# A change to a kernel

A Trainium2 kernel in raw Bass. Each change is traced through the code before it is run; then its result is given, and at the end why.

## The inputs

From the reference program:

~~~python
kernel_name = 'mk_lm_tower_d1_tok_ids1024_r4_df337a'
~~~

The reference program's inputs, by name, type and shape:

~~~text
x: int32 [8, 512]
L0_tok_weight: float32 [8000, 256]
L0_attn_w_aq: float32 [256, 8, 128]
L0_attn_w_ak: float32 [256, 8, 128]
L0_attn_w_av: float32 [256, 8, 128]
L0_attn_w_ao: float32 [8, 128, 256]
L0_ffn_Wr: float32 [256, 8]
L0_ffn_W1: float32 [8, 256, 1024]
L0_ffn_b1: float32 [8, 1024]
L0_ffn_W2: float32 [8, 1024, 256]
L0_ffn_b2: float32 [8, 256]
~~~

## The kernel

This version passes the check below. Parts that the changes do not touch are left out, as marked.

~~~python
import concourse.bass as bass
from concourse import mybir
from concourse.alu_op_type import AluOpType as ALU
from contextlib import ExitStack
F32 = mybir.dt.float32
F32R = mybir.dt.float32r
BF16 = mybir.dt.bfloat16
I32 = mybir.dt.int32
ACT = mybir.ActivationFunctionType
AX = mybir.AxisListType
P = 128
B, T, M = 8, 512, 256
H, D = 8, 128
VOCAB = 8000
N = B * T
TB = T // P
KT = M // P
NB = N // P
E, DI, TOPK = 8, 1024, 1024
# ... lines 20 to 22 left out
ROW_AT = {ib: k for k, (ib, _, _, _) in enumerate(ROWS)}
P_COLS = sum((ib + 1) * P for ib in range(TB))
PT_COL = {0: 0, 1: 512, 2: 896, 3: 1152}
# ... lines 26 to 32 stand in the diff
            return ctx.enter_context(nc.sbuf_tensor(name, shape, dt))
        def sem(name):
            return ctx.enter_context(nc.semaphore(name))
        w_qkv = {k: [sb(f"w{k}_{p}", [P, KT, H * D], F32R) for p in ("hi", "lo")] for k in "qkv"}
        w_o = [sb(f"wo_{p}", [P, H, M], F32R) for p in ("hi", "lo")]
# ... lines 38 to 47 left out
        mean_var = sb("mean_var", [P, TB, 2])
# ... lines 49 to 52 left out
        xT = [sb(f"xT_{p}", [P, KT, T], F32R) for p in ("hi", "lo")]
        q_cos, q_sin = sb("q_cos", [P, T]), sb("q_sin", [P, T])
        k_cos, k_sin = sb("k_cos", [P, T]), sb("k_sin", [P, T])
        qT = [sb(f"qT_{p}", [P, 2, T], F32R) for p in ("hi", "lo")]
# ... lines 57 to 63 stand in the diff
        pT = [sb(f"pT_{p}", [P, P_COLS], F32R) for p in ("hi", "lo")]
        oT = [sb(f"oT_{p}", [P, T], F32R) for p in ("hi", "lo")]
# ... lines 66 to 77 stand in the diff
            if isinstance(count, int) and count <= 0:
                return
            eng.wait_ge(s[name], count)
        def alone(eng):
            eng.sem_inc(s["apart"], 1)
        def batches(eng, body):
            body(0, range(8), lambda h: h >= 0)
            with eng.Fori(1, B - 1) as b:
# ... lines 86 to 94 stand in the diff
        def _(sp):
            sp.dma_start(ids[:], a["ids"][0]).then_inc(s["ids_in"], 16)
            sp.dma_start(ident[:], a["ident"][:, :]).then_inc(s["tables_in"], 16)
            sp.dma_start(mask_f, a["mask"][:, :]).then_inc(s["tables_in"], 16)
            sp.dma_start(rope_k[:], a["rope"][:, :, :]).then_inc(s["tables_in"], 16)
            for k in "qkv":
                if k == "v":
                    sp.wait_ge(s["emb_in"], 16 * TB)
                sp.dma_start(wraw[k], wsrc[k]).then_inc(s[f"w{k}_in"], 16)
# ... lines 104 to 116 stand in the diff
                after(sp, "r_evac", b)
                after(sp, "emb_in", (b + 1) * 16 * TB)
                sp.dma_start(emb_res[:], emb[:]).then_inc(s["res_in"], 16)
                if len(slots) == H:
                    sp.dma_start(ids[:], a["ids"][b + 1]).then_inc(s["ids_in"], 16)
# ... lines 122 to 127 stand in the diff
            nc.gpsimd.memset(neg_half[:], -0.5).then_inc(s["consts"], 1)
            def gather(b, blocks):
# ... lines 130 to 145 left out
            def rsqrt2(b):
                after(pool, "aggr2_done", b + 1)
                alone(pool)
                nc.gpsimd.tensor_scalar(rstd2[:], mean_var2[:, :, 1], EPS, None, ALU.add)\
                    .then_inc(s["var2_eps"], 1)
                after(pool, "var2_eps", b + 1)
                nc.gpsimd.tensor_tensor(rstd2[:], rstd2[:], neg_half[:], ALU.pow)\
                    .then_inc(s["rstd2_done"], 1)
            def norm(b, h, ks):
                alone(pool)
                for k in ks:
                    ib, _, _, col = ROWS[k]
                    pr = prob[:, h % 2, col:col + (ib + 1) * P]
                    nc.gpsimd.tensor_scalar(pr, pr, row_inv[:, h % 2, k:k + 1], 1.0,
                                            ALU.mult, ALU.mult).then_inc(s["norm_done"], 1)
            def add(b, h, x):
# ... lines 162 to 164 left out
                nc.gpsimd.tensor_tensor(cos[:], cos[:], sin[:], ALU.add).then_inc(s[f"{x}_add"], 1)
            def low(b, h, x):
# ... lines 167 to 169 left out
                nc.gpsimd.tensor_tensor(out[1][:, h % 2, :], cos[:], out[0][:, h % 2, :].bitcast(F32),
                                        ALU.subtract).then_inc(s[f"{x}_lo"], 1)
# ... lines 172 to 174 left out
            def body(b, slots, ok):
                for h in slots:
                    n = b * H + h
                    live = ok(h) and h < H
                    if live:
                        add(b, h, "q")
                    if ok(h - 2):
                        after(pool, "inv_done", 2 * (n - 2) + 2)
                        norm(b, h - 2, [3])
                    if live:
                        low(b, h, "q")
                        add(b, h, "k")
                        low(b, h, "k")
                    if len(slots) == H and h in (3, 4, 5):
                        gather(b + 1, [h - 3])
                    if len(slots) == H and h == 6:
                        rsqrt(b + 1)
                    if ok(h - 1):
                        after(pool, "inv_done", 2 * (n - 1) + 1)
                        norm(b, h - 1, [0, 1, 2])
                    if len(slots) == H and h == 5:
                        gather(b + 1, [3])
                    if h == 4 and not (isinstance(b, int) and b == 0):
                        rsqrt2(b - 1)
            batches(pool, body)
        @block.scalar
        def _(act):
            def hi_of(out, in_, name):
                nc.scalar.activation(out, in_, ACT.Copy).then_inc(s[name], 1)
            act.wait_ge(s["tables_in"], 48)
            nc.scalar.activation(ident_bf[:], ident[:], ACT.Copy).then_inc(s["w_hi"], 1)
            nc.scalar.activation(mask_bf[:], mask_f, ACT.Copy).then_inc(s["w_hi"], 1)
            nc.scalar.activation(rope_q[:], rope_k[:], ACT.Copy, scale=-1.0 / D)\
                .then_inc(s["w_hi"], 1)
            def xt(b):
                for kt in range(KT):
                    after(act, "xt_tr", KT * b + kt + 1)
                    hi_of(xT[0][:, kt, :], proj_ps[kt][:], "xt_hi")
            def exp(b, h, k):
# ... lines 214 to 219 stand in the diff
                                     bias=row_min[:, h % 2, k:k + 1], scale=-1.0,
                                     accum_out=row_sum[:, h % 2, k:k + 1]).then_inc(s["exp_done"], 1)
# ... lines 222 to 228 left out
            def qk_high(b, h, x):
                n = b * H + h
                cos, out = (q_cos, qT) if x == "q" else (k_cos, kT)
# ... lines 232 to 234 left out
            def v_high(b, h, i):
                t = V_SLOT[h][i]
# ... lines 237 to 242 stand in the diff
            xt(0)
            act.wait_ge(s["wv_in"], 16)
            hi_of(w_qkv["v"][0][:], wraw["v"], "w_hi")
            act.wait_ge(s["wo_in"], 16)
            hi_of(w_o[0][:], wraw_o, "w_hi")
            def body(b, slots, ok):
# ... lines 249 to 258 stand in the diff
                        t_high(b, h - 2, 0)
                    if ok(h - 1):
                        exp(b, h - 1, 0)
                    if live:
                        for i in range(len(V_SLOT[h])):
                            v_high(b, h, i)
                    if len(slots) == H and h == 7:
                        xt(b + 1)
                    if live:
                        qk_high(b, h, "k")
                    if ok(h - 1):
                        exp(b, h - 1, 1)
                    if ok(h - 2):
                        t_high(b, h - 2, 1)
                    if ok(h - 1):
                        exp(b, h - 1, 2)
                    if ok(h - 2):
                        t_high(b, h - 2, 2)
                    if ok(h - 1):
                        exp(b, h - 1, 3)
            batches(act, body)
        @block.vector
        def _(dve):
            def low_of(out, in_, hi, name):
                nc.vector.tensor_tensor(out, in_, hi.bitcast(F32), ALU.subtract)\
                    .then_inc(s[name], 1)
            def stats_of(b, blocks):
                after(dve, "emb_in", (b + 1) * 16 * TB)
                for tb in blocks:
                    nc.vector.bn_stats(stats[:, tb, :], emb[:, tb, :]).then_inc(s["stats_done"], 1)
# ... lines 289 to 322 left out
            def minimum(b, h, k):
                n = b * H + h
                ib, bk, pc, _ = ROWS[k]
                nc.vector.tensor_reduce(row_min[:, h % 2, k:k + 1], s_ps[bk][:, pc:pc + (ib + 1) * P],
                                        AX.X, ALU.min).then_inc(s["s_min"], 1)
# ... lines 328 to 340 left out
            def stats2_of(b, blocks):
# ... lines 342 to 344 left out
                last.then_inc(s["stats2_done"], 1)
            def aggregate2(b):
                after(dve, "stats2_done", 2 * b + 2)
                alone(dve)
                for tb in range(TB):
                    last = nc.vector.bn_aggr(mean_var2[:, tb, :], stats2[:, tb, :])
# ... lines 351 to 361 stand in the diff
                if isinstance(b, int) and b == 0 or h >= H:
                    return
# ... lines 364 to 377 left out
            def body(b, slots, ok):
# ... lines 379 to 435 left out
        def _(pe):
# ... lines 437 to 443 left out
            def xt(b):
                after(pe, "xn_ready", b + 1)
                for kt in range(KT):
                    after(pe, "k_rope" if kt else "q_rope", b * H)
                    for tb in range(TB):
                        last = nc.tensor.transpose(proj_ps[kt][:, tb * P:(tb + 1) * P],
                                                   xn[:, tb, kt * P:(kt + 1) * P], ident[:])
                    last.then_inc(s["xt_tr"], 1)
            def project(b, h, x):
                n = b * H + h
                ps = proj_ps[0 if x == "q" else 1]
                if h == 0:
                    after(pe, "xt_lo", KT * (b + 1))
                elif x == "q":
                    after(pe, "v_lo", 2 * TB * b + V_SLOT[h - 1][-1] + 1)
                elif h == 1:
# ... lines 460 to 465 stand in the diff
            def values(b, h, i):
                n = b * H + h
                g, jb = divmod(V_SLOT[h][i], TB)
                after(pe, "k_rope" if i else "q_rope", n + 1)
                products(proj_ps[i][:], [([t[:, kt, jb * P:(jb + 1) * P] for t in xT],
                                          [w[:, kt, g * 512:(g + 1) * 512] for w in w_qkv["v"]])
                                         for kt in range(KT)]).then_inc(s["v_proj"], 1)
# ... lines 473 to 508 left out
            def output(b, h, half):
# ... lines 510 to 512 left out
                if isinstance(b, int) and b == 0 and h == 0:
                    pe.wait_ge(s["w_lo"], 4)
                if hh == 0:
                    after(pe, "r_evac", b if h >= 0 else b - 1)
                for ib in (2 * half, 2 * half + 1):
                    last = products(r_ps[half][:, (ib % 2) * M:(ib % 2 + 1) * M],
                                    [([x[:, ib * P:(ib + 1) * P] for x in oT],
                                      [w[:, hh, :] for w in w_o])],
                                    start=hh == 0 and ib % 2 == 0,
# ... lines 522 to 528 stand in the diff
                    n = b * H + h
                    live = ok(h) and h < H
                    if live:
                        if isinstance(b, int) and b == 0 and h == 0:
                            pe.wait_ge(s["w_lo"], 1)
                        project(b, h, "q")
# ... lines 535 to 540 stand in the diff
                        after(pe, "norm_done", TB * (n - 2) + 2)
                        turn(b, h - 2, 0)
                    if ok(h - 1):
                        after(pe, "q_lo", n)
                        after(pe, "k_lo", n)
                        after(pe, "exp_done", TB * (n - 1))
                        scores(b, h - 1, [0])
                        after(pe, "exp_done", TB * (n - 2) + 3)
                        scores(b, h - 1, [1, 2])
                    if live:
                        if isinstance(b, int) and b == 0 and h == 0:
                            pe.wait_ge(s["w_lo"], 3)
                        for i in range(len(V_SLOT[h])):
                            values(b, h, i)
                    if len(slots) == H and h == 7:
                        xt(b + 1)
                    if ok(h - 3):
                        output(b, h - 3, 0)
                    if ok(h - 2):
                        after(pe, "norm_done", TB * (n - 2) + 4)
                        turn(b, h - 2, 1)
                    if ok(h - 3):
                        output(b, h - 3, 1)
                    if ok(h - 1):
                        after(pe, "exp_done", TB * (n - 1) + 1)
# ... lines 566 to 606 stand in the diff
        def _(pool):
            nc.gpsimd.memset(neg_half[:], -0.5).then_inc(s["r_const"], 1)
            pool.wait_ge(s["r_const"], 1)
            pool.wait_ge(s["r_aggr"], 1)
            nc.gpsimd.tensor_scalar(rstd[:], mean_var[:, :, 1], EPS, None, ALU.add)\
                .then_inc(s["r_eps"], 1)
            pool.wait_ge(s["r_eps"], 1)
            nc.gpsimd.tensor_tensor(rstd[:], rstd[:], neg_half[:], ALU.pow)\
                .then_inc(s["r_rstd"], 1)
        @block.vector
        def _(dve):
            step = [0]
            def chained(ins):
# ... lines 620 to 716 stand in the diff
        step_bits = sb("step_bits", [P, 3, EH], I32)
        step_f = sb("step_f", [P, EH])
# ... lines 719 to 735 left out
        blk_i = sb("blk_i", [P, NB], I32)
        blk_no = sb("blk_no", [P, NB], BF16)
        tok_i = sb("tok_i", [P, 1], I32)
        tok_no = sb("tok_no", [P, 1])
        hot_a = sb("hot_a", [P, NB, LIST_A], BF16)
        hot_b = sb("hot_b", [P, NB, 3, LIST_A], BF16)
# ... lines 742 to 751 stand in the diff
        got = [sb(f"got{i}", [P, CH, ROW]) for i in range(2)]
        gate = [sb(f"gate{i}", [P, CH]) for i in range(2)]
        xT = [[sb(f"e_xT{i}{p}", [P, KT, TOPK], F32R) for p in ("hi", "lo")] for i in range(2)]
        hid = sb("hid", [P, 2, HALF])
        hT = [sb(f"hT_{p}", [P, 4, HALF], F32R) for p in ("hi", "lo")]
        y = [sb(f"y{i}", [P, TB, M]) for i in range(2)]
# ... lines 758 to 765 stand in the diff
        def after(eng, name, count):
            if isinstance(count, int) and count <= 0:
                return
            eng.wait_ge(s[name], count)
        def alone(eng):
            eng.sem_inc(s["e_apart"], 1)
# ... lines 772 to 775 left out
        def experts(eng, body):
            for i in range(2):
                body(i, i, True)
            with eng.Fori(1, E // 2 - 1) as j:
                for i in range(2):
                    body(j * 2 + i, i, True)
            for i in range(2):
                body(E - 2 + i, i, i == 0)
        def wide(x):
# ... lines 785 to 793 stand in the diff
                after(sp, "w_lo2", 2 * e)
                sp.dma_start(raw1[:], a["w1"][e].rearrange("(t p) n -> p t n", p=P))\
# ... lines 796 to 802 stand in the diff
        @block.gpsimd
        def _(pool):
            nc.gpsimd.iota(iota_i[:], [[1, LIST_A]], base=0, channel_multiplier=0)\
                .then_inc(s["c_const"], 1)
            nc.gpsimd.iota(blk_i[:], [[1, NB]], base=0, channel_multiplier=0)\
                .then_inc(s["c_const"], 1)
            nc.gpsimd.iota(tok_i[:], [[1, 1]], base=0, channel_multiplier=1)\
                .then_inc(s["c_const"], 1)
            nc.gpsimd.memset(all_ones[:], 1.0).then_inc(s["c_const"], 1)
            nc.gpsimd.memset(least[:], 0).then_inc(s["c_const"], 1)
            nc.gpsimd.memset(step_f[:], float(1 << 28)).then_inc(s["c_const"], 1)
            for k in range(3):
                nc.gpsimd.memset(step_bits[:, k, :], (k + 1) << 28).then_inc(s["c_const"], 1)
# ... lines 816 to 824 left out
            def add(e, i, half):
# ... lines 826 to 829 left out
                for c in range(TB):
                    nc.gpsimd.tensor_scalar(y[half][:, c, :], y[half][:, c, :],
                                            gate[i][:, TB * half + c:TB * half + c + 1], 1.0,
                                            ALU.mult, ALU.mult).then_inc(s["y_gated"], 1)
# ... lines 834 to 844 left out
            pool.wait_ge(s["score_out"], 16)
            gather(0, 0)
            def body(e, i, more):
                if not (isinstance(e, int) and e == 0):
                    add(e - 1, 1 - i, 1)
                if more:
                    gather(e + 1, 1 - i)
                add(e, i, 0)
# ... lines 853 to 855 left out
        def _(dve):
            step = [0]
            def chained(ins):
                step[0] += 1
                ins.then_inc(s["c_step"], 1)
                dve.wait_ge(s["c_step"], step[0])
            dve.wait_ge(s["c_const"], 9)
# ... lines 863 to 865 left out
            dve.wait_ge(s["turned"], 1)
            nc.vector.tensor_copy(scoreT[:].rearrange("p g t -> p (g t)"), x_ps[:, 0:EH * P])
            dve.wait_ge(s["c_in"], 32)
            chained(nc.vector.tensor_copy(groups[:], groups_f[:]))
            dve.wait_ge(s["b1_tr"], 1)
            nc.vector.tensor_copy(b1[:], l_ps[:, 0:E * DT]).then_inc(s["b1_ready"], 1)
            with dve.Fori(0, ITERATIONS) as r:
# ... lines 873 to 884 left out
                last.then_inc(s["counted"], 1)
                nc.vector.tensor_scalar(step_bits[:], step_bits[:], 2, None,
                                        ALU.logical_shift_right)
                dve.wait_ge(s["totalled"], r + 1)
# ... lines 889 to 908 left out
            def ranks(marks, k):
                dve.wait_ge(s["ranked"], k)
# ... lines 911 to 915 left out
            mark(above, ALU.is_gt).then_inc(s["counted"], 1)
            dve.wait_ge(s["totalled"], ITERATIONS + 1)
            chained(nc.vector.tensor_scalar(need[:], l_ps[:, 0:EH], -1.0, float(TOPK),
                                            ALU.mult, ALU.add))
            mark(equal, ALU.is_equal).then_inc(s["marked"], 1)
# ... lines 921 to 927 left out
            with nc.allow_low_precision(reason="counts up to 128 are exact in bfloat16"):
                nc.vector.tensor_reduce(count_bf[:, 0, :], chosen[:], AX.X, ALU.add)\
                    .then_inc(s["marked"], 1)
            ranks(chosen, 2)
            nc.vector.scalar_tensor_tensor(rank[:], chosen[:], -4.0 * TOPK, rank[:],
                                           ALU.mult, ALU.add).then_inc(s["marked"], 1)
            dve.wait_ge(s["turned"], 2)
# ... lines 935 to 941 left out
            def one_hots(e):
# ... lines 943 to 953 left out
                nc.vector.tensor_tensor(hot_b[:, :, 2, :], hot_b[:, :, 0, :],
                                        blk_no[:].unsqueeze(2).to_broadcast([P, NB, LIST_A]),
                                        ALU.mult).then_inc(s["hot_ready"], 1)
            def write_list(e, i):
# ... lines 958 to 960 left out
                nc.vector.tensor_copy(list_tok[:], l_ps[0:LIST_A, 0:LIST_A]).then_inc(s["l_chain"], 1)
# ... lines 962 to 978 left out
            def first_bias(e, i):
                after(dve, "b1_ready", e + 1)
                after(dve, "h_hi", STEPS * (e - 1))
                nc.vector.tensor_scalar(b1_e[i][:], b1[:, bass.ds(e * DT, DT)], 1.0, None, ALU.mult)\
                    .then_inc(s["b1_ready"], 1)
# ... lines 984 to 990 left out
            def xt_low(e, i, f):
                g, kt = divmod(f, 2)
# ... lines 993 to 1005 left out
            dve.wait_ge(s["b2_in"], 16)
# ... lines 1007 to 1013 left out
            def body(e, i, more):
                for t in range(STEPS):
                    k = e * STEPS + t
                    if more and t >= 12:
                        xt_low(e + 1, 1 - i, t - 12)
                    if more and t == 15:
                        gates(e + 1, 1 - i)
                    if isinstance(e, int) and e == 0 and t in (3, 4):
                        xt_low(0, 0, t - 1)
                    if isinstance(e, int) and e == 0 and t == 4:
                        gates(0, 0)
                    after(dve, "h_hi", k + 1)
                    low(hT[1][:, t % RING, :], hid[:, t % 2, :],
                        hT[0][:, t % RING, :], "h_lo")
                    if t == LAG and not (isinstance(e, int) and e == 0):
                        results(e - 1, 1)
                    if t == DT + LAG:
                        results(e, 0)
                    if more:
                        if t == 0:
                            one_hots(e + 1)
                        if t == 5:
                            write_list(e + 1, 1 - i)
                            first_bias(e + 1, 1 - i)
                        if t in (6, 8):
                            split_weights(e + 1, 1 - i, (t - 6) // 2)
# ... lines 1040 to 1042 left out
        def _(act):
            def hi_of(out, in_, name):
                nc.scalar.activation(out, in_, ACT.Copy).then_inc(s[name], 1)
# ... lines 1046 to 1050 left out
            def xt_high(e, i, f):
                g, kt = divmod(f, 2)
# ... lines 1053 to 1059 left out
            def body(e, i, more):
                after(act, "b1_ready", e + 2)
                for t in range(STEPS):
                    k = e * STEPS + t
                    if more and t >= 12:
                        xt_high(e + 1, 1 - i, t - 12)
                    if isinstance(e, int) and e == 0 and t in (3, 4):
                        xt_high(0, 0, t - 1)
                    bias = b1_e[i][:, t % DT:t % DT + 1]
                    after(act, "up_done", k + 1)
                    after(act, "h_lo", k - 1)
                    nc.scalar.activation(hid[:, t % 2, :], up_ps[t % 2][:], ACT.Gelu, bias=bias)
                    after(act, "down_done", k - (RING - 1))
                    nc.scalar.activation(hT[0][:, t % RING, :], up_ps[t % 2][:], ACT.Gelu,
                                         bias=bias).then_inc(s["h_hi"], 1)
                    if more:
                        if t in (5, 7):
                            split_weights(e + 1, 1 - i, (t - 5) // 2)
            experts(act, body)
        @block.tensor
        def _(pe):
            PARTS = [(0, 0), (0, 1), (1, 0)]
            def turn_halves(out, in_):
                for g in range(EH):
                    last = nc.tensor.transpose(out[:, g * P:(g + 1) * P], in_[:, g, :], ident[:])
                last.then_inc(s["turned"], 1)
            def total(which, out):
# ... lines 1087 to 1090 left out
            pe.wait_ge(s["c_in"], 32)
            nc.tensor.transpose(l_ps[:, 0:E * DT], b1_rows[:], ident[0:E * DT, 0:E * DT])\
                .then_inc(s["b1_tr"], 1)
            pe.wait_ge(s["b1_ready"], 1)
            with pe.Fori(0, ITERATIONS) as r:
                pe.wait_ge(s["counted"], r + 1)
                total(0, l_ps[:, 0:3 * EH]).then_inc(s["totalled"], 1)
            pe.wait_ge(s["counted"], ITERATIONS + 1)
            total(0, l_ps[:, 0:EH]).then_inc(s["totalled"], 1)
            for k in range(2):
                pe.wait_ge(s["marked"], k + 1)
                total(1, l_ps[:, 0:EH]).then_inc(s["ranked"], 1)
            pe.wait_ge(s["marked"], 3)
            turn_halves(x_ps, rank)
            def write_list(e):
# ... lines 1106 to 1111 left out
                last.then_inc(s["listed"], 1)
            def turn(e, i, f):
                g, kt = divmod(f, 2)
# ... lines 1115 to 1119 left out
                last.then_inc(s["e_xt_tr"], 1)
            def up(e, i, t):
# ... lines 1122 to 1130 left out
                last.then_inc(s["up_done"], 1)
            def down(e, i, t):
# ... lines 1133 to 1144 left out
                last.then_inc(s["down_done"], 1)
# ... lines 1146 to 1148 left out
            def body(e, i, more):
                for t in range(STEPS):
                    if t == 0:
                        after(pe, "e_xt_lo", 4 * e + 2)
                        after(pe, "w_lo2", 2 * e + 2)
                    if t == DT:
                        after(pe, "e_xt_lo", 4 * e + 4)
                    up(e, i, t)
                    if t >= LAG:
                        down(e, i, t - LAG)
                    elif not (isinstance(e, int) and e == 0):
                        down(e - 1, 1 - i, STEPS + t - LAG)
                    if more and t == 2:
                        write_list(e + 1)
                    if more and 11 <= t < 15:
                        turn(e + 1, 1 - i, t - 11)
                    if isinstance(e, int) and e == 0 and t in (2, 3):
                        turn(0, 0, t)
            experts(pe, body)
            for t in range(LAG):
                down(E - 1, 1, STEPS + t - LAG)
def build(nc, a):
    ctx = ExitStack()
    with ctx:
        def sb(name, shape):
# ... lines 1174 to 1186 stand in the diff
    import concourse.bacc as bacc
    from concourse.bass_utils import run_bass_kernel_spmd
# ... lines 1189 to 1211 left out
    a["rows"] = nc.dram_tensor("routed_rows", (N, ROW), F32, kind="Internal").ap()
# ... lines 1213 to 1215 left out
~~~

## The check

Each version is built for the chip and then run in the instruction-level simulator with its race detector on. The run must end, and the outputs must be finite and agree with the reference within bounds. A version can fail by a data race, a semaphore race, a deadlock, NaN or inf, wrong values, a read of memory that it has not written, or a refusal by the build. The simulator fills memory that was never written with NaN and refuses most reads of bytes that still belong to an earlier tile.

## Change 1, to the kernel above

~~~diff
--- before.py
+++ after.py
@@ -26,7 +26,7 @@
 T_FILLS = [([(2, 2), (2, 3), (3, 3)], 896), ([(0, 0), (0, 1), (0, 2), (0, 3)], 0),
            ([(1, 1), (1, 2), (1, 3)], 512)]
 V_SLOT = {0: [0, 1], 1: [2], 2: [3], 3: [4], 4: [5], 5: [6], 6: [7], 7: []}
-def build_attention(nc, a, ident, h2, x2, wr, shared):
+def build_attention(nc, a, ident, h2, x2_pair, x2, x2T, wr, logit, early, shared):
     ctx = ExitStack()
     with ctx:
         def sb(name, shape, dt=F32):
@@ -57,7 +57,7 @@
         kT = [sb(f"kT_{p}", [P, 2, T], F32R) for p in ("hi", "lo")]
         v = [sb(f"v_{p}", [P, 2 * TB, 4 * D], F32R) for p in ("hi", "lo")]
         prob = sb("prob", [P, 2, P_COLS])
-        mask_f = prob[:, 0, 0:P]
+        mask_f = k_cos[:, 0:P]
         row_min = sb("row_min", [P, 2, TB])
         row_sum = sb("row_sum", [P, 2, TB])
         row_inv = sb("row_inv", [P, 2, TB])
@@ -66,12 +66,13 @@
         bank = [ctx.enter_context(nc.psum_tensor(f"bank{i}", [P, 512], F32)) for i in range(8)]
         proj_ps, s_ps, r_ps = bank[0:2], bank[2:4], bank[6:8]
         o_ps, t_ps = bank[4], [bank[5], bank[4], bank[5]]
+        l_ps = bank[5][:, 3 * P:3 * P + TB * E]
         names = """wq_in wk_in wv_in wo_in tables_in w_hi w_lo consts
             ids_in emb_in res_in stats_done aggr_done var_eps rstd_done xn_ready xt_tr xt_hi xt_lo
             q_proj k_proj v_proj q_rope k_rope q_add k_add q_hi k_hi q_lo k_lo v_hi v_lo
             s_done s_min exp_done inv_done norm_done t_done t_hi t_lo o_done o_hi o_lo
             out_done r_evac
-            stats2_done aggr2_done var2_eps rstd2_done apart""".split()
+            stats2_done aggr2_done var2_eps rstd2_done apart x2_tr x2_copied l_done l_kept""".split()
         s = {n: sem(n) for n in names} | shared
         block = ctx.enter_context(nc.Block())
         def after(eng, name, count):
@@ -86,9 +87,11 @@
                 body(b, range(8), lambda h: True)
             body(B - 1, range(11), lambda h: h < H)
         wsrc = {k: a[f"w{k}"].rearrange("(t p) n -> p t n", p=P) for k in "qkv"}
-        wraw = {k: x2[:, 8 * i:8 * i + 8, :].rearrange("p (t g) m -> p t (g m)", t=KT)
-                for i, k in enumerate("qkv")}
-        wraw_o = x2[:, 24:32, :]
+        wraw = {"q": early["raw1"][:],
+                "k": early["raw2"][:].rearrange("p (t g) m -> p t (g m)", t=KT),
+                "v": x2_pair[:].rearrange("p t n -> p (t n)").rearrange("p (t n) -> p t n", t=KT)}
+        wraw_o = prob[:].rearrange("p i c -> p (i c)")[:, 0:H * M]\
+            .rearrange("p (h m) -> p h m", h=H)
         out_b = a["out"].rearrange("(b p) m -> p b m", p=P)
         rows_b = a["rows"].rearrange("(b p) m -> p b m", p=P)
         @block.sync
@@ -104,13 +107,15 @@
             sp.dma_start(wraw_o, a["wo"].rearrange("h d m -> d h m")).then_inc(s["wo_in"], 16)
             sp.dma_start(wr[:], a["wr"].rearrange("(t p) e -> p t e", p=P))\
                 .then_inc(s["wr_in"], 16)
+            sp.dma_start(early["groups_f"][:], a["groups"][:, :, :]).then_inc(s["c_in"], 16)
+            sp.dma_start(early["b1_rows"][:], a["b1"].rearrange("e (t p) -> (e t) p", p=P))\
+                .then_inc(s["c_in"], 16)
             def store_h2(b):
                 after(sp, "r_evac", b + 1)
                 sp.dma_start(out_b[:, bass.ds(b * TB, TB), :], h2[:]).then_inc(s["h2_out"], 16)
             def store_x2(b):
                 after(sp, "x2_ready", TB * (b + 1))
-                sp.dma_start(rows_b[:, bass.ds(b * TB, TB), 0:M], x2[:, bass.ds(b * TB, TB), :])\
-                    .then_inc(s["x2_out"], 16)
+                sp.dma_start(rows_b[:, bass.ds(b * TB, TB), 0:M], x2).then_inc(s["x2_out"], 16)
             def body(b, slots, ok):
                 if not (isinstance(b, int) and b == 0):
                     store_h2(b - 1)
@@ -122,6 +127,10 @@
                 if not (isinstance(b, int) and b == 0):
                     store_x2(b - 1)
             batches(sp, body)
+            sp.dma_start(early["raw1"][:], a["w1"][0].rearrange("(t p) n -> p t n", p=P))\
+                .then_inc(s["raw_in"], 16)
+            sp.dma_start(early["raw2"][:], a["w2"][0].rearrange("(t p) m -> p t m", p=P))\
+                .then_inc(s["raw_in"], 16)
             store_h2(B - 1)
         @block.gpsimd
         def _(pool):
@@ -214,6 +223,8 @@
                 n = b * H + h
                 ib, bk, pc, col = ROWS[k]
                 w = (ib + 1) * P
+                if isinstance(b, int) and b == 0 and h == 0 and k == 0:
+                    act.wait_ge(s["w_lo"], 4)
                 after(act, "s_min", TB * n + (1, 3, 3, 4)[k])
                 after(act, "t_done", 3 * (n - 2) + 3)
                 nc.scalar.activation(prob[:, h % 2, col:col + w], s_ps[bk][:, pc:pc + w], ACT.Exp,
@@ -237,6 +248,16 @@
                 after(act, "v_proj", 2 * TB * b + t + 1)
                 after(act, "o_done", (b - 1) * H + 4 * (t // TB) + 4)
                 hi_of(v[0][:, t, :], proj_ps[i][:], "v_hi")
+            def x2_copy(b, kt):
+                after(act, "x2_tr", KT * b + kt + 1)
+                after(act, "l_done", b)
+                nc.scalar.activation(x2T[:, kt, :], proj_ps[1][:], ACT.Copy)\
+                    .then_inc(s["x2_copied"], 1)
+            def keep_logits(b):
+                after(act, "l_done", b + 1)
+                nc.scalar.activation(
+                    logit[:, bass.ds(b * TB, TB), :],
+                    l_ps.rearrange("p (t e) -> p t e", e=E), ACT.Copy).then_inc(s["l_kept"], 1)
             for k in "qk":
                 act.wait_ge(s[f"w{k}_in"], 16)
                 hi_of(w_qkv[k][0][:], wraw[k], "w_hi")
@@ -249,10 +270,14 @@
                 for h in slots:
                     n = b * H + h
                     live = ok(h) and h < H
+                    if h in (6, 7) and not (isinstance(b, int) and b == 0):
+                        x2_copy(b - 1, h - 6)
                     if ok(h - 3):
                         after(act, "o_done", n - 3 + 1)
                         after(act, "out_done", n - 3)
                         hi_of(oT[0][:], o_ps[:], "o_hi")
+                    if h == 7 and not (isinstance(b, int) and b == 0):
+                        keep_logits(b - 1)
                     if live:
                         qk_high(b, h, "q")
                     if ok(h - 2):
@@ -351,11 +376,11 @@
                 last.then_inc(s["aggr2_done"], 1)
             def normalise2(b, blocks):
                 after(dve, "rstd2_done", b + 1)
-                if isinstance(b, int) and b == 0:
-                    dve.wait_ge(s["w_lo"], 4)
+                after(dve, "x2_out", 16 * b)
+                after(dve, "x2_tr", KT * b)
                 for tb in blocks:
                     nc.vector.tensor_scalar(
-                        x2[:, bass.ds(b * TB + tb, 1), :].rearrange("p o m -> p (o m)"),
+                        x2[:, tb, :],
                         h2[:, tb, :], mean_var2[:, tb, 0:1], rstd2[:, tb:tb + 1],
                         ALU.subtract, ALU.mult).then_inc(s["x2_ready"], 1)
             def layernorm2(b, h, half):
@@ -460,6 +485,8 @@
                     after(pe, "v_lo", 2 * TB * b + 2)
                 else:
                     after(pe, "k_rope", n)
+                    if h in (6, 7) and not (isinstance(b, int) and b == 0):
+                        after(pe, "x2_copied", KT * (b - 1) + h - 5)
                 products(ps[:], [([w[:, kt, h * D:(h + 1) * D] for w in w_qkv[x]],
                                   [t[:, kt, :] for t in xT]) for kt in range(KT)])\
                     .then_inc(s[f"{x}_proj"], 1)
@@ -522,7 +549,25 @@
                                     stop=hh == H - 1 and ib % 2 == 1)
                 if half:
                     last.then_inc(s["out_done"], 1)
+            def x2_turn(b, kt, n):
+                after(pe, "x2_ready", TB * (b + 1))
+                after(pe, "k_rope", n + 1)
+                for tb in range(TB):
+                    last = nc.tensor.transpose(proj_ps[1][:, tb * P:(tb + 1) * P],
+                                               x2[:, tb, kt * P:(kt + 1) * P], ident[:])
+                last.then_inc(s["x2_tr"], 1)
+            def logits(b):
+                after(pe, "x2_copied", KT * (b + 1))
+                after(pe, "l_kept", b)
+                for tb in range(TB):
+                    for kt in range(KT):
+                        last = nc.tensor.matmul(l_ps[:, tb * E:(tb + 1) * E],
+                                                x2T[:, kt, tb * P:(tb + 1) * P], wr[:, kt, :],
+                                                start=tb == 0 and kt == 0,
+                                                stop=tb == TB - 1 and kt == KT - 1)
+                last.then_inc(s["l_done"], 1)
             pe.wait_ge(s["tables_in"], 48)
+            pe.wait_ge(s["wr_in"], 16)
             xt(0)
             def body(b, slots, ok):
                 for h in slots:
@@ -535,6 +580,8 @@
                         if isinstance(b, int) and b == 0 and h == 0:
                             pe.wait_ge(s["w_lo"], 2)
                         project(b, h, "k")
+                    if h == 7 and not (isinstance(b, int) and b == 0):
+                        logits(b - 1)
                     if ok(h - 3):
                         weigh(b, h - 3)
                     if ok(h - 2):
@@ -566,41 +613,36 @@
                         scores(b, h - 1, [3])
                     if ok(h - 2):
                         turn(b, h - 2, 2)
+                    if h in (5, 6) and not (isinstance(b, int) and b == 0):
+                        x2_turn(b - 1, h - 5, n)
             batches(pe, body)
 LIST_A = 32
 CH = TOPK // P
 HALF = 512
 DT = DI // P
 ROW = M + E
-def build_router(nc, a, ident, h2, x2, wr, score, score_rows, shared):
+def build_router(nc, a, ident, h2, x2, x2T, wr, logit, score, score_rows, shared):
     ctx = ExitStack()
     with ctx:
         def sb(name, shape, dt=F32):
             return ctx.enter_context(nc.sbuf_tensor(name, shape, dt))
-        NG = NB // TB
-        xT = sb("r_xT", [P, 2, KT, TB * P])
-        lT = sb("r_lT", [E, 2, TB * P])
+        OLD = NB - TB
         top = sb("r_top", [P, NB])
         total = sb("r_total", [P, NB])
-        logit = sb("r_logit", [P, NB, E])
         stats, mean_var = sb("r_stats", [P, TB, 6]), sb("r_mean_var", [P, TB, 2])
         rstd, neg_half = sb("r_rstd", [P, TB]), sb("r_neg_half", [P, TB])
-        x_ps = [[ctx.enter_context(nc.psum_tensor(f"rx{i}{kt}", [P, TB * P], F32))
-                 for kt in range(KT)] for i in range(2)]
-        lT_ps = [ctx.enter_context(nc.psum_tensor(f"r_lT_ps{i}", [E, TB * P], F32))
-                 for i in range(2)]
-        l_ps = ctx.enter_context(nc.psum_tensor("r_logits", [P, NB, E], F32))
-        names = "r_tr r_copy0 r_copy1 r_logitsT r_lT r_logits_done r_step r_exp r_score r_const r_aggr r_eps r_rstd".split()
+        x_ps = [ctx.enter_context(nc.psum_tensor(f"rx{kt}", [P, TB * P], F32)) for kt in range(KT)]
+        l_ps = ctx.enter_context(nc.psum_tensor("r_logits", [P, TB, E], F32))
+        names = "r_tr r_copy0 r_copy1 r_logits_done r_step r_sub r_exp r_score r_const r_aggr r_eps r_rstd".split()
         s = {n: ctx.enter_context(nc.semaphore(n)) for n in names} | shared
         block = ctx.enter_context(nc.Block())
+        rows_b = a["rows"].rearrange("(b p) m -> p b m", p=P)
         @block.sync
         def _(sp):
             sp.wait_ge(s["x2_ready"], NB)
-            sp.dma_start(a["rows"].rearrange("(b p) m -> p b m", p=P)[:, NB - TB:NB, 0:M],
-                         x2[:, NB - TB:NB, :]).then_inc(s["x2_out"], 16)
-            sp.wait_ge(s["r_score"], 1)
-            sp.dma_start(a["rows"].rearrange("(b p) m -> p b m", p=P)[:, :, M:ROW],
-                         score_rows[:]).then_inc(s["score_out"], 16)
+            sp.dma_start(rows_b[:, OLD:NB, 0:M], x2).then_inc(s["x2_out"], 16)
+            sp.wait_ge(s["r_score"], 4)
+            sp.dma_start(rows_b[:, :, M:ROW], score_rows[:]).then_inc(s["score_out"], 16)
             sp.wait_ge(s["h2_out"], 16 * B)
             sp.wait_ge(s["x2_out"], 16 * B)
         @block.gpsimd
@@ -620,97 +662,77 @@
                 step[0] += 1
                 ins.then_inc(s["r_step"], 1)
                 dve.wait_ge(s["r_step"], step[0])
-            def copy_half(g):
-                dve.wait_ge(s["r_tr"], 2 * g + 2)
-                if g >= 2:
-                    dve.wait_ge(s["r_logitsT"], g - 1)
-                nc.vector.tensor_copy(xT[:, g % 2, 1, :], x_ps[g % 2][1][:])\
-                    .then_inc(s["r_copy1"], 1)
+            def below_top(blocks, src):
+                n = blocks.stop - blocks.start
+                chained(nc.vector.tensor_reduce(top[:, blocks], src, AX.X, ALU.max))
+                nc.vector.tensor_tensor(logit[:, blocks, :], src,
+                                        top[:, blocks].unsqueeze(2).to_broadcast([P, n, E]),
+                                        ALU.subtract).then_inc(s["r_sub"], 1)
+            def shares(blocks, k):
+                n = blocks.stop - blocks.start
+                dve.wait_ge(s["r_exp"], k)
+                chained(nc.vector.tensor_reduce(total[:, blocks], logit[:, blocks, :], AX.X, ALU.add))
+                chained(nc.vector.reciprocal(total[:, blocks], total[:, blocks]))
+                over = total[:, blocks].unsqueeze(2).to_broadcast([P, n, E])
+                nc.vector.tensor_tensor(score_rows[:, blocks, :], logit[:, blocks, :], over,
+                                        ALU.mult).then_inc(s["r_score"], 1)
+                nc.vector.tensor_tensor(score[:, :, blocks].rearrange("p e b -> p b e"),
+                                        logit[:, blocks, :], over, ALU.mult)\
+                    .then_inc(s["r_score"], 1)
+            old, new = slice(0, OLD), slice(OLD, NB)
             for tb in range(TB):
                 last = nc.vector.bn_stats(stats[:, tb, :], h2[:, tb, :])
             chained(last)
             for tb in range(TB):
                 last = nc.vector.bn_aggr(mean_var[:, tb, :], stats[:, tb, :])
             last.then_inc(s["r_aggr"], 1)
-            for g in range(2):
-                copy_half(g)
+            below_top(old, logit[:, old, :])
             dve.wait_ge(s["r_rstd"], 1)
             for tb in range(TB):
-                nc.vector.tensor_scalar(x2[:, NB - TB + tb, :], h2[:, tb, :], mean_var[:, tb, 0:1],
+                nc.vector.tensor_scalar(x2[:, tb, :], h2[:, tb, :], mean_var[:, tb, 0:1],
                                         rstd[:, tb:tb + 1], ALU.subtract, ALU.mult)\
                     .then_inc(s["x2_ready"], 1)
-            for g in range(2, NG):
-                copy_half(g)
-            dve.wait_ge(s["r_logits_done"], NG)
-            chained(nc.vector.tensor_reduce(top[:], l_ps[:], AX.X, ALU.max))
-            nc.vector.tensor_tensor(logit[:], l_ps[:], top[:].unsqueeze(2).to_broadcast([P, NB, E]),
-                                    ALU.subtract).then_inc(s["r_exp"], 1)
-            dve.wait_ge(s["r_exp"], 2)
-            chained(nc.vector.tensor_reduce(total[:], logit[:], AX.X, ALU.add))
-            chained(nc.vector.reciprocal(total[:], total[:]))
-            nc.vector.tensor_tensor(score_rows[:], logit[:],
-                                    total[:].unsqueeze(2).to_broadcast([P, NB, E]), ALU.mult)\
-                .then_inc(s["r_score"], 1)
-            nc.vector.tensor_tensor(score[:].rearrange("p e b -> p b e"), logit[:],
-                                    total[:].unsqueeze(2).to_broadcast([P, NB, E]), ALU.mult)\
-                .then_inc(s["r_score"], 1)
+            shares(old, 1)
+            dve.wait_ge(s["r_tr"], 2)
+            nc.vector.tensor_copy(x2T[:, 1, :], x_ps[1][:]).then_inc(s["r_copy1"], 1)
+            dve.wait_ge(s["r_logits_done"], 1)
+            below_top(new, l_ps[:])
+            shares(new, 2)
         @block.scalar
         def _(act):
-            for g in range(NG + 1):
-                if g < NG:
-                    act.wait_ge(s["r_tr"], 2 * g + 1)
-                    if g >= 2:
-                        act.wait_ge(s["r_logitsT"], g - 1)
-                    nc.scalar.activation(xT[:, g % 2, 0, :], x_ps[g % 2][0][:], ACT.Copy)\
-                        .then_inc(s["r_copy0"], 1)
-                if g >= 1:
-                    u = g - 1
-                    act.wait_ge(s["r_logitsT"], u + 1)
-                    if u >= 2:
-                        act.wait_ge(s["r_logits_done"], u - 1)
-                    nc.scalar.activation(lT[:, u % 2, :], lT_ps[u % 2][:], ACT.Copy)\
-                        .then_inc(s["r_lT"], 1)
-            act.wait_ge(s["r_exp"], 1)
-            nc.scalar.activation(logit[:], logit[:], ACT.Exp).then_inc(s["r_exp"], 1)
+            act.wait_ge(s["r_sub"], 1)
+            nc.scalar.activation(logit[:, 0:OLD, :], logit[:, 0:OLD, :], ACT.Exp)\
+                .then_inc(s["r_exp"], 1)
+            act.wait_ge(s["r_tr"], 1)
+            nc.scalar.activation(x2T[:, 0, :], x_ps[0][:], ACT.Copy).then_inc(s["r_copy0"], 1)
+            act.wait_ge(s["r_sub"], 2)
+            nc.scalar.activation(logit[:, OLD:NB, :], logit[:, OLD:NB, :], ACT.Exp)\
+                .then_inc(s["r_exp"], 1)
         @block.tensor
         def _(pe):
-            pe.wait_ge(s["wr_in"], 16)
-            for g in range(NG + 2):
-                if g < NG:
-                    pe.wait_ge(s["x2_ready"], TB * (g + 1))
-                    for kt in range(KT):
-                        if g >= 2:
-                            pe.wait_ge(s[f"r_copy{kt}"], g - 1)
-                        for tb in range(TB):
-                            last = nc.tensor.transpose(x_ps[g % 2][kt][:, tb * P:(tb + 1) * P],
-                                                       x2[:, TB * g + tb, kt * P:(kt + 1) * P],
-                                                       ident[:])
-                        last.then_inc(s["r_tr"], 1)
-                if 1 <= g <= NG:
-                    u = g - 1
-                    if u >= 2:
-                        pe.wait_ge(s["r_lT"], u - 1)
-                    for kt in range(KT):
-                        pe.wait_ge(s[f"r_copy{kt}"], u + 1)
-                        last = nc.tensor.matmul(lT_ps[u % 2][:], wr[:, kt, :], xT[:, u % 2, kt, :],
-                                                start=kt == 0, stop=kt == KT - 1)
-                    last.then_inc(s["r_logitsT"], 1)
-                if g >= 2:
-                    u = g - 2
-                    pe.wait_ge(s["r_lT"], u + 1)
-                    for tb in range(TB):
-                        last = nc.tensor.transpose(l_ps[:, TB * u + tb, :],
-                                                   lT[:, u % 2, tb * P:(tb + 1) * P],
-                                                   ident[0:E, 0:E])
-                    last.then_inc(s["r_logits_done"], 1)
-def build_experts(nc, a, ident, score, shared):
+            pe.wait_ge(s["x2_ready"], NB)
+            for kt in range(KT):
+                for tb in range(TB):
+                    last = nc.tensor.transpose(x_ps[kt][:, tb * P:(tb + 1) * P],
+                                               x2[:, tb, kt * P:(kt + 1) * P], ident[:])
+                last.then_inc(s["r_tr"], 1)
+            for kt in range(KT):
+                pe.wait_ge(s[f"r_copy{kt}"], 1)
+            for tb in range(TB):
+                for kt in range(KT):
+                    last = nc.tensor.matmul(l_ps[:, tb, :], x2T[:, kt, tb * P:(tb + 1) * P],
+                                            wr[:, kt, :], start=tb == 0 and kt == 0,
+                                            stop=tb == TB - 1 and kt == KT - 1)
+            last.then_inc(s["r_logits_done"], 1)
+def build_experts(nc, a, ident, score, early, shared):
     ctx = ExitStack()
     with ctx:
         def sb(name, shape, dt=F32):
             return ctx.enter_context(nc.sbuf_tensor(name, shape, dt))
         def ps(name, shape=(P, 512)):
             return ctx.enter_context(nc.psum_tensor(name, list(shape), F32))
-        groups_f, groups = sb("groups_f", [P, 2, P]), sb("groups", [P, 2, P], BF16)
+        groups_f, b1_rows, raw1, raw2 = (early[n] for n in ("groups_f", "b1_rows", "raw1", "raw2"))
+        groups = sb("groups", [P, 2, P], BF16)
         EH = 2
         scoreT = sb("scoreT", [P, EH, P])
         least = sb("least", [P, EH], I32)
@@ -742,10 +764,8 @@
         list_tok = sb("list_tok", [LIST_A, LIST_A])
         list_f = sb("list_f", [LIST_A, LIST_A])
         tokens = [sb(f"tokens{i}", [P, CH], I32) for i in range(2)]
-        raw1, raw2 = sb("raw1", [P, KT, DI]), sb("raw2", [P, DT, M])
         w1 = [[sb(f"w1_{i}{p}", [P, KT, DI], F32R) for p in ("hi", "lo")] for i in range(2)]
         w2 = [[sb(f"w2_{i}{p}", [P, DT, M], F32R) for p in ("hi", "lo")] for i in range(2)]
-        b1_rows = sb("b1_rows", [E * DT, P])
         b1 = sb("b1", [P, E * DT])
         b1_e = [sb(f"b1_e{i}", [P, DT]) for i in range(2)]
         b2 = sb("b2", [P, E, M])
@@ -758,8 +778,8 @@
         up_ps = [ps("up0"), ps("up1")]
         y_ps = [[ps("y00"), ps("y01")], [ps("y10"), ps("y11")]]
         x_ps, l_ps = ps("x_ps"), ps("l_ps")
-        names = """c_in b2_in c_const c_step counted totalled marked ranked turned b1_tr b1_ready
-            raw_in w_hi2 w_lo2 up_done down_done h_hi h_lo e_xt_tr e_xt_hi e_xt_lo hot_ready listed
+        names = """b2_in c_const c_step counted totalled marked ranked turned b1_tr b1_ready
+            w_hi2 w_lo2 up_done down_done h_hi h_lo e_xt_tr e_xt_hi e_xt_lo hot_ready listed
             tok_ready rows_in0 rows_in1 gate_ready y_b2 y_gated added0 added1 l_chain e_apart""".split()
         s = {n: ctx.enter_context(nc.semaphore(n)) for n in names} | shared
         block = ctx.enter_context(nc.Block())
@@ -785,9 +805,6 @@
             return x.unsqueeze(2).to_broadcast([P, E, NB])
         @block.sync
         def _(sp):
-            sp.dma_start(groups_f[:], a["groups"][:, :, :]).then_inc(s["c_in"], 16)
-            sp.dma_start(b1_rows[:], a["b1"].rearrange("e (t p) -> (e t) p", p=P))\
-                .then_inc(s["c_in"], 16)
             sp.dma_start(b2[:], a["b2"].rearrange("(o e) m -> o e m", o=1).to_broadcast([P, E, M]))\
                 .then_inc(s["b2_in"], 16)
             def load(e):
@@ -796,7 +813,6 @@
                     .then_inc(s["raw_in"], 16)
                 sp.dma_start(raw2[:], a["w2"][e].rearrange("(t p) m -> p t m", p=P))\
                     .then_inc(s["raw_in"], 16)
-            load(0)
             experts(sp, lambda e, i, more: load(e + 1) if more else None)
             for half in range(2):
                 sp.wait_ge(s[f"added{half}"], 16 * TB * E)
@@ -1174,13 +1190,18 @@
             return ctx.enter_context(nc.sbuf_tensor(name, shape, F32))
         score, score_rows = sb("score", [P, E, NB]), sb("score_rows", [P, NB, E])
         ident = sb("ident", [P, P])
+        early = {"groups_f": sb("groups_f", [P, 2, P]), "b1_rows": sb("b1_rows", [E * DT, P]),
+                 "raw1": sb("raw1", [P, KT, DI]), "raw2": sb("raw2", [P, DT, M])}
         shared = {n: ctx.enter_context(nc.semaphore(n))
-                  for n in "wr_in x2_ready h2_out x2_out score_out".split()}
-        with (nc.sbuf_tensor("x2", [P, NB, M], F32) as x2, nc.sbuf_tensor("h2", [P, TB, M], F32) as h2,
-              nc.sbuf_tensor("wr", [P, KT, E], F32) as wr):
-            build_attention(nc, a, ident, h2, x2, wr, shared)
-            build_router(nc, a, ident, h2, x2, wr, score, score_rows, shared)
-        build_experts(nc, a, ident, score, shared)
+                  for n in "wr_in c_in raw_in x2_ready h2_out x2_out score_out".split()}
+        with (nc.sbuf_tensor("x2", [P, 2, TB * M], F32) as x2_pair,
+              nc.sbuf_tensor("h2", [P, TB, M], F32) as h2, nc.sbuf_tensor("wr", [P, KT, E], F32) as wr,
+              nc.sbuf_tensor("logit", [P, NB, E], F32) as logit):
+            x2 = x2_pair[:, 0, :].rearrange("p (t m) -> p t m", m=M)
+            x2T = x2_pair[:, 1, :].rearrange("p (t n) -> p t n", t=KT)
+            build_attention(nc, a, ident, h2, x2_pair, x2, x2T, wr, logit, early, shared)
+            build_router(nc, a, ident, h2, x2, x2T, wr, logit, score, score_rows, shared)
+        build_experts(nc, a, ident, score, early, shared)
 def kernel(x, L0_tok_weight, L0_attn_w_aq, L0_attn_w_ak, L0_attn_w_av, L0_attn_w_ao,
            L0_ffn_Wr, L0_ffn_W1, L0_ffn_b1, L0_ffn_W2, L0_ffn_b2):
     import numpy as np
~~~

### Trace

1. Diff inventory.
- Signature: `build_attention` gains `x2_pair`, `x2T`, `logit`, `early`.
- `mask_f` moves from `prob` to `k_cos[:, 0:P]`.
- `l_ps = bank[5][:, 384:416]`; new semaphores `x2_tr x2_copied l_done l_kept`.
- `wraw` q, k, v move to `raw1`, `raw2`, `x2_pair`; `wraw_o` moves to `prob`.
- SP: `c_in` loads go early, `store_x2` reads a one-batch `x2`, and the expert-0 weights load at the end (`raw_in`).
- ACT: `exp` waits for `w_lo` 4; `x2_copy` at h 6 and 7, `keep_logits` at h 7.
- DVE: `normalise2` swaps its `w_lo` wait for `x2_out` and `x2_tr`.
- PE: `project` waits for `x2_copied`; `x2_turn` at h 5 and 6, `logits` at h 7; a `wr_in` wait.
- Router: only the last batch is turned; softmax is split into old and new blocks; waits are rewritten.
- Experts: buffers and first loads come from `early`. Top level: `x2_pair`, `logit` and the shared semaphores.

2. Shapes. `raw1` is [P,2,1024], the q weight's shape. `raw2` is [P,8,256], which regroups to [P,2,1024]. `x2_pair` is [P,2,1024], flat 2048, and matches v. `prob` holds 2·1280 = 2560 columns and `wraw_o` needs 8·256 = 2048. All fit. `x2` shrinks from 32 KiB to 8 KiB per partition; `early` adds about 17.5 KiB and `logit` 1 KiB outside the router, so attention does not grow.

3. Mask in `k_cos`. ACT reads it in the `mask_bf` copy after `tables_in` 48. The first k rope needs `k_proj`, hence `w_lo` 2, which rests on ACT's later q and k high copies. ACT is FIFO, so the mask read has finished. Closed by `pe.wait_ge(s["w_lo"], 2)`.

4. Wo in `prob`. The first write of `prob` is `exp(0,0,0)`, now behind `act.wait_ge(s["w_lo"], 4)`. ACT's `hi_of(w_o...)` is issued before the body, so ACT does not withhold the input. Where DVE makes the fourth low half is left out; were it behind an `exp_done` wait there would be a cycle, but no printed line shows that.

5. PE and ACT handoff for `proj_ps[1]`, batch b=1. Slot 5 end: `x2_turn(0,0,13)` waits `x2_ready` 4 and `k_rope` 14, then `x2_tr`=1. ACT slot 6 top: `x2_copy(0,0)`, `x2_copied`=1. PE slot 6 `project k` waits 2·0+6−5=1. Slot 6 end gives `x2_tr`=2, ACT slot 7 top gives `x2_copied`=2, and PE slot 7 waits for 2. The counts agree. For b=7 they are 13 and 14, also in step. `values` at these slots uses only i=0, bank 0.

6. Reuse of `x2T`. `x2_copy(b-1)` waits `l_done` b−1, so the preceding batch's `logits` has read `x2T`. `logits(b-1)` waits `l_kept` b−1. These close.

7. Does `logits` disturb accumulation in bank 5? Its eight matmuls are contiguous on PE, with one start and one stop. Columns 384 to 415 lie beyond fills 0 and 2, each three blocks of 128, i.e. 0 to 383. Turns do not depend on old bits. The values survive.

8. Does another engine use bank 5 while PE or ACT does? The columns are disjoint, but the Trainium skill's PSUM page says a collision goes by bank and quadrant, with disjoint columns of one bank included. In slot 7 PE issues `logits(b-1)`, `weigh(b,4)`, then waits `norm_done` TB·(n−2)+2 and issues `turn(b,5,0)` into `t_ps[0]`, bank 5. Pool's `norm(b,5,[0,1,2])` sits in its slot 6, so this count does not depend on ACT's slot 7. ACT in slot 7 waits `o_done` of that `weigh`, runs `hi_of(oT...)`, then `keep_logits` reads bank 5. The only wait on `l_kept` is in the next batch's `logits`. The body of `turn` is left out, but the diff leaves it unchanged and `l_kept` is a new name, so it cannot wait on `l_kept`. ACT's later `t_high(b,5,0)` orders ACT after PE's turn, not the turn after `keep_logits`. Therefore, by the printed lines, PE's write and ACT's read of bank 5 are unordered, from b=1 on.

9. The other side: `logits` writes bank 5 after `turn(b,4,2)` of slot 6. `x2_copied` 2b comes after ACT's `t_high(b,4,2)` in FIFO order, closing the ACT reader. DVE's low read of that fill is in left-out lines; its order is not visible.

10. One-batch `x2` against its store. Batch 1: `normalise2(1)` waits `x2_out` 16, the store of batch 0, and `x2_tr` 2. Batch 6: it waits `x2_out` 96, the stores of batches 0 to 5. The store of batch 6 is issued by SP in body 7 and raises `x2_out` to 112. The router then writes batch 7 into the same bytes: `nc.vector.tensor_scalar(x2[:, tb, :]...)` after `r_aggr`, `below_top` and `r_rstd`. None of these rests on `x2_out`. The router's SP waits for 128 only at its end. In the old code batch 7 had its own slot, so no wait was needed. Now the DMA read of batch 6 and this DVE write have no printed completion wait between them. A block boundary might order engines; issue of a DMA is still not its completion. PE's reads of batch 6 are finished, since `l_done` 7 fed `keep_logits(6)`.

11. Router counts. `r_sub` goes 1, 2; `r_exp` 1, 2; `r_score` reaches 4 after two `shares`, matching SP's wait. `old` is 0..28, all filled by `keep_logits` for batches 0 to 6; `new` is 28..32 from PSUM. `below_top(old)` subtracts in place, and `Exp` waits `r_sub` 1. `x2T[:, 1]` is written by DVE and `x2T[:, 0]` by ACT; PE waits for both. No cycle: DVE's `r_exp` 1 needs only `r_sub` 1.

12. Early loads. `raw1` and `raw2` are refilled after SP has waited `x2_ready` 28, long after both weight halves were made. `c_in` still reaches 32 and `raw_in` 32 for expert 0, each loaded once. Operands are legal: GpSimd touches no PSUM, and DMA touches only SBUF and DRAM.

13. Weighing. Counts and values look consistent, so wrong numbers or a hang are not the expected failure. Two orders are missing: bank 5 between `keep_logits` and `turn(b,5,0)`, met first, in batch 1; and `x2` between the batch-6 store and the router's normalisation. Both are data races. The remaining doubts are how strictly disjoint columns of a bank are judged and whether a block's end drains DMAs. The forecast is a data race, first at bank 5.

Verdict before the run: it fails with a data race (chance of passing: 17 in 100).

### Result

The version failed with a data race.

~~~text
PsumBankConflict: PSUM bank conflict (core 0): PE WRITE(bank5) and the earlier DVE READ(bank5) both use PSUM bank 5, partitions 0-31, and nothing orders them: the earlier instruction is DVE instruction #293 and engine PE is only synchronized with DVE instructions through #292.
Prior Instruction I-2366 : DVE TensorTensor wait:S[t_hi]>=R[DVE_tmp_2294] out=[dt.float32r@pT_lo_set+512:[[1280, 128], [1, 384]]] in=[dt.float32@bank5_set:[[512, 128], [1, 384]], dt.float32@pT_hi_set+512:[[1280, 128], [1, 384]]] op=AluOpType.subtract  update:S[t_lo]++1
Current Instruction I-4139 :  PE Matmult wait:S[l_kept]>=R[PE_tmp_3351] out=[dt.float32@bank5_set+384:[[512, 128], [1, 8]]] in=[dt.float32@wr_set:[[16, 128], [1, 8]], dt.float32@x2_set+1024:[[2048, 128], [1, 128]]] start_tensor_calc=True stop_tensor_calc=False tile_size=(128, 128) tile_position=(0, 0) 
~~~

## Trying a fix

The message pairs PE's write in `logits`, bank 5 columns 384 to 391, with the earlier DVE #293, the `t_lo` subtraction of fill 2 (`pT_lo`+512, 384 columns). PE is synchronized with DVE only through #292. Step 9 left this order open. In slot 7 `logits(b - 1)` follows `turn(b, 4, 2)`; its waits, `x2_copied` and `l_kept`, are on ACT's semaphores and do not cover DVE #293. The added `l_ps` in bank 5 sets it off. With three fills a head, head 4's last low half brings `t_lo` to 3*(n-3)+3 = 3*(n-2), which PE must await. `weigh(b, 4)` likely needs it next anyway. Two same slips remain: step 8's `turn(b, 5, 0)` against `keep_logits`, and step 10's router write of `x2` against the batch-6 store, counted 16*(B-1).

~~~diff
--- before.py
+++ after.py
@@ -557,5 +557,6 @@
                                                x2[:, tb, kt * P:(kt + 1) * P], ident[:])
                 last.then_inc(s["x2_tr"], 1)
-            def logits(b):
+            def logits(b, n):
+                after(pe, "t_lo", 3 * (n - 2))
                 after(pe, "x2_copied", KT * (b + 1))
                 after(pe, "l_kept", b)
@@ -582,9 +583,11 @@
                         project(b, h, "k")
                     if h == 7 and not (isinstance(b, int) and b == 0):
-                        logits(b - 1)
+                        logits(b - 1, n)
                     if ok(h - 3):
                         weigh(b, h - 3)
                     if ok(h - 2):
                         after(pe, "norm_done", TB * (n - 2) + 2)
+                        if h == 7 and not (isinstance(b, int) and b == 0):
+                            after(pe, "l_kept", b)
                         turn(b, h - 2, 0)
                     if ok(h - 1):
@@ -689,4 +692,5 @@
             below_top(old, logit[:, old, :])
             dve.wait_ge(s["r_rstd"], 1)
+            dve.wait_ge(s["x2_out"], 16 * (B - 1))
             for tb in range(TB):
                 nc.vector.tensor_scalar(x2[:, tb, :], h2[:, tb, :], mean_var[:, tb, 0:1],
~~~

The `t_lo` wait puts DVE's read before `logits`, and `l_kept` b puts ACT's read before the next turn. That wait stands after `weigh(b, 4)`, whose `o_done` ACT needs before `keep_logits`, so no cycle is visible. `x2_out` 112 needs only stores already issued, and batch 7's store follows the wait. The risks are left-out DVE code whose order could make the `t_lo` wait cyclic, and a later fault in the router or experts. A pass is more likely than not. Chance of passing: 83 in 100.

The patched version passed the check.

The `t_lo` wait is the one that orders the reported pair, and the run with all three waits passed in the simulator; the patched version was not run on a chip. The `l_kept` and `x2_out` waits were not tested alone, so neither is proven necessary. PE gives up overlapping `turn(b, 5, 0)` with `keep_logits`, and DVE gives up normalising batch 7 during the batch-6 store. That `weigh` likely waits for `t_lo` is a guess at left-out lines.

## Why change 1 failed

The deciding rule is in the message and the Trainium skill's PSUM page: accesses by two engines collide by bank and quadrant, disjoint columns included. In the passing kernel no `logits` stood before `weigh`; likely a `t_lo` wait inside `weigh` (left out) protected later turns. A chip would be harmed if the accesses overlap in time, with `PSUM_COLLISION` and wrong reads.

The trace in hindsight. The outcome was right, but another pair was ranked first. Step 9 held the real pair and left it open: "its order is not visible".

Step 13 is false in "Two orders are missing": the reported pair is one more, which the count leaves out. It is also false in "bank 5 between `keep_logits` and `turn(b,5,0)`, met first": `logits` writes bank 5 earlier in the same slot.

Step 8's pair and step 10's `x2` pair were not reported and were not run alone. By the printed lines both orders are missing; the patched version supplies each with a wait. For `x2` the race is likely real, since no printed wait of the router's DVE covers the completion of the batch-6 store.

Step 4 left a possible cycle open. The reported matmul waits on a register count, so it lies in the batch loop; PE had passed batch 0, whose scores wait for `exp_done`, so the `w_lo` wait did not hang.

To carry over. When a new PSUM tile is put into spare columns of a bank in use, list every read and write of that bank by another engine in the same quadrants, before and after each new access, and find for each pair a wait that orders it; a semaphore raised by ACT covers DVE's read of the same fill only if ACT raised it after an order behind that read.
